# A change to a kernel

A Trainium2 kernel in raw Bass. Each change is traced through the code before it is run; then its result is given, and at the end why.

## The inputs

From the reference program:

~~~python
kernel_name = 'mk_prb_d2_jaxref_r4_c920f0'
~~~

The reference program's inputs, by name, type and shape:

~~~text
L0_attn_x: float32 [8, 512, 256]
L0_attn_W_in: float32 [1024, 256]
L0_attn_conv_w: float32 [512, 1, 4]
L0_attn_conv_b: float32 [512]
L0_attn_W_xproj: float32 [48, 512]
L0_attn_W_dt: float32 [512, 16]
L0_attn_b_dt: float32 [512]
L0_attn_A_log: float32 [512, 16]
L0_attn_D_param: float32 [512]
L0_attn_W_out: float32 [256, 512]
L0_ffn_w_gate: float32 [704, 256]
L0_ffn_w_up: float32 [704, 256]
L0_ffn_w_down: float32 [256, 704]
L1_attn_w_qkv: float32 [768, 256]
L1_attn_b_qkv: float32 [768]
L1_attn_w_out: float32 [256, 256]
L1_attn_b_out: float32 [256]
L1_ffn_wqkv: float32 [2, 256, 1536]
L1_ffn_q_scale: float32 [2, 64]
L1_ffn_k_scale: float32 [2, 64]
L1_ffn_wo: float32 [2, 512, 256]
L1_ffn_ln_g: float32 [2, 256]
L1_ffn_ln_b: float32 [2, 256]
L1_ffn_w1: float32 [2, 256, 1364]
L1_ffn_b1: float32 [2, 1364]
L1_ffn_w2: float32 [2, 682, 256]
L1_ffn_b2: float32 [2, 256]
~~~

## The kernel

This version passes the check below. Parts that the changes do not touch are left out, as marked.

~~~python
from contextlib import ExitStack
import numpy as np
import concourse.bass as bass
from concourse import mybir
ALU = mybir.AluOpType
ACT = mybir.ActivationFunctionType
F32 = mybir.dt.float32
BF16 = mybir.dt.bfloat16
U32 = mybir.dt.uint32
AX = mybir.AxisListType
P = 128
EXPONENT = 0x7F800000
# ... lines 13 to 17 left out
    def at(self, it, k):
        assert 0 <= k <= self.per, (k, self.per)
        return it * self.per + k + 1
# ... lines 21 to 25 left out
        self.sem, self.s, self.eng, self.it, self.k = sem, sem.s, eng, 0, 0
    def turn(self, it):
        self.it, self.k = it, 0
    def at(self, k):
        return self.sem.at(self.it, k)
# ... lines 31 to 40 left out
def fp4_steps(dve, st, src, out, blk, work, p, n):
    g = n // 16
    amax, scale, inv = blk[0:p, 0, 0:g], blk[0:p, 1, 0:g], blk[0:p, 2, 0:g]
# ... lines 44 to 62 left out
def fp4_part(dve, st, rows, blk, work, p, n, part):
    g = n // 16
    amax, scale, inv = blk[0:p, 0, 0:g], blk[0:p, 1, 0:g], blk[0:p, 2, 0:g]
# ... lines 66 to 80 left out
def mamba_and_fp4_ffn(nc, io, W, x1_dram, bc_dram, NB):
    T, D, DI, NS, R, I = 512, 256, 512, 16, 16, 704
    TT, DC, IC = T // P, D // P, DI // P
# ... lines 84 to 86 left out
    GROUPS = NS // NG
# ... lines 88 to 92 left out
    XQ, TURN_XQ, TAKE_XQ = [11, 15, 18], 29, 30
# ... lines 94 to 115 left out
    with ExitStack() as ctx:
# ... lines 117 to 126 left out
        cols = sb("cols", [P, 3, IC])
# ... lines 128 to 162 left out
        ps_t = ctx.enter_context(nc.psum_tensor("ps_t", [P, 512], F32))
        ps_o = ps_t[:, :].rearrange("p (t d) -> p t d", t=2)
# ... lines 165 to 180 left out
        w_turned = ctx.enter_context(nc.semaphore("a_w_turned"))
        w_copied = ctx.enter_context(nc.semaphore("a_w_copied"))
        w_steps = S("a_w_steps", 3 * (FP4_STEPS + 1), "dve")
        s_zero = ctx.enter_context(nc.semaphore("a_zeroed"))
        s_aneg = ctx.enter_context(nc.semaphore("a_negA"))
# ... lines 186 to 234 left out
        stored = W["a_stored"]
        sems["sp"].append(stored)
# ... lines 237 to 254 left out
        def _(sp):
# ... lines 256 to 300 left out
            def tail(b):
                sp.wait_ge(x1_ready.s, x1_ready.at(b, 2))
                sp.dma_start(x1_dram[b].rearrange("(t p) d -> p t d", p=P), xr[:, :, :]).then_inc(stored.s, 16)
# ... lines 304 to 308 left out
            def body(b, prev, more, more2):
                for s in range(-2, SCANS):
# ... lines 311 to 328 left out
                    if s == STORE + 2:
                        sp.wait_ge(stored.s, stored.at(b, 0))
# ... lines 331 to 344 left out
        def _(pool):
# ... lines 346 to 357 left out
            def prepare(n, s):
                if s == NORM[0]:
                    pool.wait_ge(x_steps.s, x_steps.at(n, 2 * TT + 1))
                    pool.wait_ge(xn_ready.s, xn_ready.at(n, 0))
                    pool.tensor_tensor(veps[:, :], mv[:, :, 1], eps[:, :], ALU.add).then_inc(g_steps.s, 1)
# ... lines 363 to 366 left out
                for t in range(TT):
                    if s == NORM[t] and (not isinstance(n, int) or n not in (0, NB)):
                        pool.tensor_scalar(xn[:, t, :], xn[:, t, :], mv[:, t, 0:1], rstd[:, t:t + 1],
                                           ALU.subtract, ALU.mult).then_inc(xn_ready.s, 1)
# ... lines 371 to 383 left out
            def add_delta(m, c):
                pool.wait_ge(soft.s, soft_at(m, "ln", c))
                pool.tensor_tensor(delta[:, c, :], delta[:, c, :], xin[:, c, 3:], ALU.add).then_inc(delta_ready.s, 1)
            def weigh_u(b, c):
                pool.tensor_tensor(du[:, c % 2, :], delta[:, c, :], u[:, c, :], ALU.mult).then_inc(du_ready.s, 1)
# ... lines 389 to 442 left out
        def _(dve):
# ... lines 444 to 456 left out
            def negative():
                dve.wait_ge(s_aneg, 1 + 5 * IC)
                dve.tensor_scalar(a_neg[:, :, :], a_neg[:, :, :], -1.0, None, ALU.mult).then_inc(s_aneg, 1)
            def normalise(n):
                dve.wait_ge(g_steps.s, g_steps.at(n, 2))
                for t in range(TT):
                    dve.tensor_scalar(xn[:, t, :], xn[:, t, :], mv[:, t, 0:1], rstd[:, t:t + 1],
                                      ALU.subtract, ALU.mult).then_inc(xn_ready.s, 1)
# ... lines 465 to 470 left out
            def prepare(n, s):
# ... lines 472 to 481 left out
                if s in XQ:
                    part = XQ.index(s)
# ... lines 484 to 491 left out
            def gate_y(b, c):
# ... lines 493 to 498 left out
                dve.tensor_tensor(y[:, c, :], ps_y[:, :], z[:, c, :], ALU.mult).then_inc(y_ready.s, 1)
            def ffn(b, s, prev, more):
                for t in range(TT):
                    begin = (HIDDEN if more else HIDDEN_L)[t]
                    if begin <= s < begin + 3:
                        rows, blk = h[:, HB[t], :], blk_h[:, HB[t], :, :]
                        if s == begin:
# ... lines 506 to 513 left out
                            dve.tensor_tensor(rows.rearrange("p (a n) -> p a n", a=2), ps_p[:, :, 0:HALF],
                                              sg[:, :].rearrange("p (a n) -> p a n", a=2), ALU.mult).then_inc(h_ready.s, 1)
                            dve.wait_ge(h_ready.s, h_ready.at(b, t + 1))
                        part = s - begin
# ... lines 518 to 537 left out
            def body(b, prev, more):
                flat = lambda ap: ap.rearrange("p n t -> p (n t)")
                for s in range(SCANS):
# ... lines 541 to 555 left out
                    dve.tensor_tensor(tile, h_all, bcC[:, s % ROWS, :, :], ALU.mult).then_inc(weighed.s, 1)
            batches(dve, first, body, tail)
        @block.scalar
        def _(act):
# ... lines 560 to 577 left out
            def softplus(m, c):
# ... lines 579 to 583 left out
                act.activation(xin[:, c, 3:], ps_t[:, :], ACT.Abs, bias=cols[:, 1, c:c + 1]).then_inc(soft.s, 1)
                act.activation(delta[:, c, :], ps_t[:, :], ACT.Relu, bias=cols[:, 1, c:c + 1]).then_inc(soft.s, 1)
# ... lines 586 to 604 left out
            def prepare(n, s):
# ... lines 606 to 623 left out
                for c in range(IC):
                    if s == U[c]:
# ... lines 626 to 634 left out
                        act.activation(to, ps_p[:, c % 2, :], ACT.Silu, bias=cols[:, 0, c:c + 1]).then_inc(u_ready.s, 1)
# ... lines 636 to 668 left out
            def take_x1(b, i):
                act.wait_ge(x1_sum.s, x1_sum.at(b, i + 1))
                act.activation(xr[:, 2 * i:2 * i + 2, :], ps_o, ACT.Copy).then_inc(x1_ready.s, 1)
# ... lines 672 to 685 left out
            def ffn(b, s, more):
                take_half(b, s, 0, more)
                if s == (TAKE_SUM if more else TAKE_SUM_L):
                    act.wait_ge(ffn_sum.s, ffn_sum.at(b, 1))
                    act.activation(xr[:, 0:2, :], ps_o, ACT.Copy).then_inc(ffn_ready.s, 1)
# ... lines 691 to 699 left out
            def first(n):
# ... lines 701 to 704 left out
                for c in range(IC):
# ... lines 706 to 709 left out
                    act.activation(u[:, c, :], X_BANKS[c], ACT.Silu, bias=cols[:, 0, c:c + 1]).then_inc(u_ready.s, 1)
# ... lines 711 to 718 left out
                for c in range(3):
                    act.wait_ge(dt_proj.s, dt_proj.at(n, c + 1))
                    act.activation(xin[:, c, 3:], DT_BANKS[c], ACT.Abs, bias=cols[:, 1, c:c + 1]).then_inc(soft.s, 1)
                    act.activation(delta[:, c, :], DT_BANKS[c], ACT.Relu, bias=cols[:, 1, c:c + 1]).then_inc(soft.s, 1)
# ... lines 723 to 1044 left out
def sparse_weights(W):
    D, DC = 256, 2
    w, at = W["gate_up"], 0
# ... lines 1048 to 1054 left out
def load_sparse_weights(eng, io, W):
    D = 256
    w_qkv, w_o, v_bias, o_bias, qk_bias, head_mask = sparse_weights(W)
# ... lines 1058 to 1064 left out
def block_sparse_attention(nc, io, W, x1_dram, xn_dram, base_dram, NB):
    T, D, NH, HD = 512, 256, 16, 16
    TT, DC, G = T // P, D // P, 4
    PARTS = [[(0, 0)], [(0, 1), (0, 2)], [(0, 3), (1, 3)], [(1, 0)], [(1, 1), (1, 2)]]
    QUADS, GROUPS, SLOTS = 5, 10, 3
    with ExitStack() as ctx:
# ... lines 1071 to 1075 left out
        w_qkv, w_o, v_bias, o_bias, qk_bias, head_mask = sparse_weights(W)
        xn, res = W["rows"], W["sum"]
        pair_mask = sb("b_pair_mask", [P, 2])
        row_mask = sb("b_row_mask", [P, 2])
        sixteenths = sb("b_sixteenths", [P, 8])
        ones_row = sb("b_ones_row", [P, 2])
        swap = sb("b_swap", [P, G, 2, HD])
# ... lines 1083 to 1086 left out
        xb = sb("b_xb", [P, TT, D])
# ... lines 1088 to 1100 left out
        o_num = sb("b_o_num", [P, T])
        o_den = sb("b_o_den", [P, T])
        num = sb("b_num", [P, T])
        den = sb("b_den", [P, T])
        inv = sb("b_inv", [P, T])
        oT = sb("b_oT", [P, DC, T])
        ps_s = ctx.enter_context(nc.psum_tensor("b_ps_s", [P, 4, 512], F32))
        ps_t = ctx.enter_context(nc.psum_tensor("b_ps_t", [P, 3, 512], F32))
        ps_o = ctx.enter_context(nc.psum_tensor("b_ps_o", [P, 512], F32))
        s_w = W["b_weights"]
        s_const = ctx.enter_context(nc.semaphore("b_const"))
        s_mask = ctx.enter_context(nc.semaphore("b_mask"))
# ... lines 1113 to 1134 left out
        xb_ready = S("b_xb", 1, "pool")
# ... lines 1136 to 1143 left out
        pv_done = S("b_pv", DC * QUADS, "pe")
        first_out = S("b_first_out", DC, "act")
        o_ready = S("b_o_ready", DC, "pool")
        out_parts = S("b_out_parts", DC, "dve")
        inv_ready = S("b_inv_ready", DC, "dve")
        inv_swapped = S("b_inv_swapped", DC, "pe")
        oT_ready = S("b_oT_ready", DC, "dve")
        out_done = S("b_out", 1, "pe")
        res_ready = S("b_res_ready", 1, "dve")
        xn_stored = S("b_xn_stored", 16, "sp")
        stored = W["b_stored"]
        sems["sp"].append(stored)
        x_in = S("b_x_in", 16, "sp")
        xb_in = S("b_xb_in", 16, "sp")
        v_steps = S("b_v_steps", TT, "dve")
        ticks = S("b_ticks", 1, "dve")
        mv_ready = S("b_mv", TT, "dve")
        g_steps = S("b_g_steps", 1, "pool")
# ... lines 1162 to 1167 stand in the diff
        def query_heads(k):
            return (0, 1) if k % 2 == 0 else (2, 3)
        def key_heads(k):
            return (2, 3) if k % 2 == 0 else (0, 1)
        def pair_of(m, k):
            return (1, 1, 0, 1, 0, 1, 0, 1, 0, 1)[k] if m else (1, 1, 1, 0, 1, 0, 1, 1, 0, 1)[k]
# ... lines 1174 to 1186 left out
        def _(sp):
# ... lines 1188 to 1195 left out
            def load_xb(n):
                sp.wait_ge(res_ready.s, res_ready.at(n, 0))
                sp.dma_start(xb[:, :, :], tiles(x1_dram[n])).then_inc(xb_in.s, 16)
            def put_rows(b):
                sp.wait_ge(res_ready.s, res_ready.at(b, 1))
                sp.dma_start(tiles(base_dram[b]), res[:, :, :]).then_inc(stored.s, 16)
# ... lines 1202 to 1227 left out
        def _(pool):
# ... lines 1229 to 1231 left out
            pool.memset(sixteenths[:, :], 0.0).then_inc(s_const, 1)
            pool.memset(swap[:, :, :, :], 0.0).then_inc(s_const, 1)
            pool.wait_ge(s_const, 2)
            pool.affine_select(out=sixteenths[:, :], in_=sixteenths[:, :], compare_op=ALU.not_equal, fill=1.0,
                               base=0, pattern=[[-HD, 8]], channel_multiplier=1).then_inc(s_const, 1)
            for f in range(2):
                pool.affine_select(out=swap[:, :, f, :], in_=swap[:, :, f, :], compare_op=ALU.not_equal, fill=1.0,
                                   base=-HD * (1 - f), pattern=[[-2 * HD, G], [-1, HD]], channel_multiplier=1)\
                    .then_inc(s_const, 1)
            pool.memset(negmax[:, :, :, :], 0.0).then_inc(s_const, 1)
# ... lines 1242 to 1244 left out
            last.then_inc(s_const, 1)
            pool.memset(mhalf[:, :], -0.5)
            pool.memset(eps[:, :], LN_EPS).then_inc(s_const, 1)
            pool.wait_ge(s_const, CONSTANTS)
            pool.wait_ge(s_w, 16 * 6)
            pool.wait_ge(s_mask, MASKS)
            def root(n):
                pool.wait_ge(mv_ready.s, mv_ready.at(n, TT))
                pool.tensor_tensor(veps[:, :], mv[:, :, 1], eps[:, :], ALU.add).then_inc(g_steps.s, 1)
                pool.wait_ge(g_steps.s, g_steps.at(n, 1))
                pool.tensor_tensor(rstd[:, :], veps[:, :], mhalf[:, :], ALU.pow).then_inc(rstd_ready.s, 1)
            def add_bias(n):
                pool.wait_ge(xb_in.s, xb_in.at(n, 16))
                pool.tensor_tensor(xb[:, :, :], xb[:, :, :], bc(o_bias[:, :].unsqueeze(1), [P, TT, D]), ALU.add)\
                    .then_inc(xb_ready.s, 1)
            def mask(n, m, e, uses, b):
# ... lines 1261 to 1264 left out
                pool.tensor_scalar(ka[:, m, e, :], raw[:, 1, :], row_mask[:, e:e + 1], ones_row[:, e:e + 1],
                                   ALU.mult, ALU.add).then_inc(masked.s, 1)
# ... lines 1267 to 1273 left out
            def place_v(n, m):
                pool.wait_ge(v_taken.s, v_taken.at(n, 1))
                pool.wait_ge(pv_done.s, pv_done.at(n, 0) if m else pv_done.at(n, 0) - QUADS)
                add_v_bias(m)
            def part_out(b, m):
                pool.wait_ge(first_out.s, first_out.at(b, m + 1))
                pool.wait_ge(out_parts.s, out_parts.at(b, m))
                pool.tensor_tensor(o_num[:, :], o_raw[:, :], bc(row_mask[:, 0:1], [P, T]), ALU.mult)
                pool.tensor_scalar(o_den[:, :], o_raw[:, :], row_mask[:, 1:2], None, ALU.mult).then_inc(o_ready.s, 1)
# ... lines 1283 to 1310 left out
        def _(dve):
# ... lines 1312 to 1314 left out
            dve.wait_ge(s_const, CONSTANTS)
            dve.tensor_tensor(pair_mask[:, :], head_mask[:, 0:2], head_mask[:, 2:4], ALU.add).then_inc(s_mask, 1)
# ... lines 1317 to 1319 left out
            dve.tensor_scalar(row_mask[:, :], pair_mask[:, :], 4.0, None, ALU.mult).then_inc(s_mask, 1)
# ... lines 1321 to 1331 left out
            def norm(n):
                dve.wait_ge(rstd_ready.s, rstd_ready.at(n, 1))
                dve.wait_ge(xn_stored.s, xn_stored.at(n, 0))
                for t in range(TT):
                    dve.tensor_scalar(xn[:, t, :], x_sb[:, t, :], mv[:, t, 0:1], rstd[:, t:t + 1],
                                      ALU.subtract, ALU.mult).then_inc(xn_ready.s, 1)
# ... lines 1338 to 1354 left out
            def add_maxima(n, m):
                dve.wait_ge(max_turned.s, max_turned.at(n, m + 1))
                dve.wait_ge(masked.s, masked.at(n, 2 * m + 2))
                for e in range(2):
                    dve.scalar_tensor_tensor(qa[:, m, e, :], ps_s[:, 0, :], ones_row[:, e:e + 1], qa[:, m, e, :],
                                             ALU.mult, ALU.add).then_inc(qa_ready.s, 1)
            def take_second_out(b, m):
                dve.wait_ge(pv_done.s, pv_done.at(b, m * QUADS + QUADS))
                dve.wait_ge(o_ready.s, o_ready.at(b, m + 1))
                dve.wait_ge(oT_ready.s, oT_ready.at(b, m))
                dve.scalar_tensor_tensor(num[:, :], ps_o[:, :], row_mask[:, 1:2], o_num[:, :], ALU.mult, ALU.add)
                dve.scalar_tensor_tensor(den[:, :], ps_o[:, :], row_mask[:, 0:1], o_den[:, :], ALU.mult, ALU.add)\
                    .then_inc(out_parts.s, 1)
            def invert(b, m, part):
                cols = slice(part * P, (part + 1) * P)
                if part == 0:
                    dve.wait_ge(out_parts.s, out_parts.at(b, m + 1))
                    dve.wait_ge(inv_swapped.s, inv_swapped.at(b, m))
                last = dve.reciprocal(inv[:, cols], den[:, cols])
                if part == 3:
                    last.then_inc(inv_ready.s, 1)
            def divide(b, m):
                dve.wait_ge(inv_swapped.s, inv_swapped.at(b, m + 1))
                dve.wait_ge(out_done.s, out_done.at(b, 0))
                dve.tensor_tensor(oT[:, m, :], num[:, :], ps_s[:, 0, :], ALU.mult).then_inc(oT_ready.s, 1)
            def take_v(n):
                dve.wait_ge(v_proj.s, v_proj.at(n, 1))
                dve.wait_ge(v_ready.s, v_ready.at(n, 0))
                dve.tensor_copy(v_rows[:, :, :], ps_s[:, 0:2, :].rearrange("p a (t d) -> p (a t) d", t=2)).then_inc(v_taken.s, 1)
            def add_rows(b):
                dve.wait_ge(xb_ready.s, xb_ready.at(b, 1))
                dve.wait_ge(stored.s, stored.at(b, 0))
                dve.wait_ge(out_done.s, out_done.at(b, 1))
                dve.tensor_tensor(res[:, :, :], ps_s[:, 0:2, :].rearrange("p a (t d) -> p (a t) d", t=2), xb[:, :, :], ALU.add)\
                    .then_inc(res_ready.s, 1)
# ... lines 1390 to 1408 left out
            def body(b, prev, more, more2):
                n = b + 1
                for k in range(GROUPS):
                    half(b, 0, k, more)
                    if prev:
                        if k == 0:
                            take_second_out(b - 1, 1)
                        if 2 <= k <= 5:
                            invert(b - 1, 1, k - 2)
                        if k == 7:
                            divide(b - 1, 1)
                    if k == 8:
                        add_maxima(b, 1)
                    if prev and k == 9:
                        add_rows(b - 1)
                for k in range(GROUPS):
                    half(b, 1, k, more)
                    if k == 0:
                        take_second_out(b, 0)
                    if 1 <= k <= 4:
                        invert(b, 0, k - 1)
                    if k == 7:
                        divide(b, 0)
                    if more and k == 5:
                        take_v(n)
                    if more2 and k == 6:
                        statistics(n + 1)
                    if more and k == 8:
                        add_maxima(n, 0)
# ... lines 1438 to 1448 stand in the diff
            seed(act, sems["act"], done_ahead)
            def take_x(n, h, b, use):
                k, half = h // 2, slice(256 * (h % 2), 256 * (h % 2) + 256)
                act.wait_ge(filled.s, used(b, use))
                act.activation(xT[:, k, half], bank(use)[:, 0:256], ACT.Copy).then_inc(emptied.s, 1)
# ... lines 1454 to 1467 left out
            def pt_free(b, m, i, prev):
                if i == 0 and (m or prev):
                    act.wait_ge(pv_done.s, pv_done.at(b, m * QUADS) - 1)
                if i == 1:
                    act.wait_ge(pv_done.s, pv_done.at(b, m * QUADS))
                if i == 3:
                    act.wait_ge(pv_done.s, pv_done.at(b, m * QUADS + 1))
                if i == 4:
                    act.wait_ge(pv_done.s, pv_done.at(b, m * QUADS + 2))
            def take_first_out(b, m):
                act.wait_ge(pv_done.s, pv_done.at(b, m * QUADS + 3))
                act.wait_ge(o_ready.s, o_ready.at(b, m))
                act.activation(o_raw[:, :], ps_o[:, :], ACT.Copy).then_inc(first_out.s, 1)
# ... lines 1481 to 1507 left out
        def _(pe):
# ... lines 1509 to 1521 left out
            def project_qk(n, m, keys, b, use, x_use):
                if keys == 0:
                    pe.wait_ge(emptied.s, used(b, x_use))
                free(b, use)
                at = (DC * keys + m) * P
                for k in range(DC):
                    last = pe.matmul(bank(use), w_qkv[:, k, at:at + P], xT[:, k, :], start=(k == 0), stop=(k == DC - 1))
                last.then_inc(filled.s, 1)
            def project_v(n, ts):
                for t in ts:
                    for k in range(DC):
                        last = pe.matmul(ps_s[:, t // 2, t % 2 * D:t % 2 * D + D], xT[:, k, t * P:(t + 1) * P],
                                         w_qkv[:, k, 2 * D:3 * D], start=(k == 0), stop=(k == DC - 1))
                if ts[-1] == TT - 1:
                    last.then_inc(v_proj.s, 1)
# ... lines 1537 to 1571 left out
            def turn_maxima(n, m):
                pe.wait_ge(max_ready.s, max_ready.at(n, m * GROUPS + GROUPS))
                for t in range(TT):
                    last = pe.transpose(ps_s[:, 0, t * P:(t + 1) * P], negmax[:, m, t, :], ident[:, :])
                last.then_inc(max_turned.s, 1)
            def weigh(b, m, i, uses, b_used):
                pe.wait_ge(emptied.s, used(b_used, uses["p", m, 2 * i + 1, 1]))
                if i == 0:
                    pe.wait_ge(v_ready.s, v_ready.at(b, m + 1))
                    pe.wait_ge(out_parts.s, out_parts.at(b, m))
# ... lines 1582 to 1586 left out
                for n, (q, c) in enumerate(work):
                    e, blk = PARTS[q][c]
                    w = T // len(PARTS[q])
                    for g in range(G):
                        last = pe.matmul(attended(ps_o[rows(g), :], blk), v[:, blk, 8 * m + 2 * g + e, :],
                                         shaped(pt[:, q % SLOTS, g, c * w:(c + 1) * w], blk),
                                         start=(i in (0, 3) and n == 0), stop=(i in (2, 4) and n == len(work) - 1),
                                         skip_group_check=True)
                last.then_inc(pv_done.s, 1)
            def swap_inverse(b, m):
                pe.wait_ge(inv_ready.s, inv_ready.at(b, m + 1))
                pe.matmul(ps_s[:, 0, :], swap[:, :, :, :].rearrange("p g f d -> p (g f d)"), inv[:, :], start=True, stop=True)\
                    .then_inc(inv_swapped.s, 1)
            def project_out(b):
                pe.wait_ge(oT_ready.s, oT_ready.at(b, DC))
                for t in range(TT):
                    for k in range(DC):
                        last = pe.matmul(ps_s[:, t // 2, t % 2 * D:t % 2 * D + D], oT[:, k, t * P:(t + 1) * P], w_o[:, k, :],
                                         start=(k == 0), stop=(k == DC - 1))
                last.then_inc(out_done.s, 1)
            def first():
# ... lines 1608 to 1614 stand in the diff
                    if k >= 2:
                        pe.wait_ge(max_ready.s, max_ready.at(0, k - 1))
                    score(0, 0, k, k % 2)
                    if k in (1, 3):
# ... lines 1619 to 1624 stand in the diff
                pe.wait_ge(max_ready.s, max_ready.at(0, GROUPS + 1))
                score(0, 1, 1, 1)
            def body(b, prev, more, more2):
                n = b + 1
                uses = USES if more else LAST
                for k in range(GROUPS):
# ... lines 1631 to 1643 left out
                    if k == 8:
                        if prev:
                            pe.wait_ge(oT_ready.s, oT_ready.at(b, 0))
# ... lines 1647 to 1649 left out
                    if more:
                        for h in turned_at(0, k):
                            turn_x(n, h, b, uses["x", h])
                        for keys in projected_at(0, k):
                            project_qk(n, 0, keys, b, uses["qk", 0, keys], uses["x", 3])
                    if prev and k == 7:
                        pe.wait_ge(max_ready.s, max_ready.at(b, 2 * GROUPS - 1))
                        swap_inverse(b - 1, 1)
                    if prev and k == 9:
                        pe.wait_ge(qa_ready.s, qa_ready.at(b, 4))
                        project_out(b - 1)
                for k in range(GROUPS):
                    if more:
                        if k == 1:
                            if prev:
                                pe.wait_ge(res_ready.s, res_ready.at(b, 0))
# ... lines 1666 to 1688 left out
                    if more and k == 8:
                        pe.wait_ge(oT_ready.s, oT_ready.at(b, 1))
# ... lines 1691 to 1693 left out
                    if more and k == 4:
                        pe.wait_ge(max_ready.s, max_ready.at(n, 6))
                        project_v(n, (0, 1))
                    if more and k == 5:
                        project_v(n, (2, 3))
                    if more:
                        for keys in projected_at(1, k):
                            project_qk(n, 1, keys, b, uses["qk", 1, keys], uses["x", 3])
                    if k == 7:
# ... lines 1703 to 1711 stand in the diff
    FULL = (JC - 1) * P
    for name, shape in (("c_w_qkv", [P, 2, 3 * INNER]), ("c_w_o", [P, INNER // P, D]), ("c_w_1", [P, 2, 2 * FULL + P]),
                        ("c_w_2", [P, JC, D]), ("c_ln_cols", [P, L, 2, 2]), ("c_b1_cols", [P, L, 2, JC]),
                        ("c_b2_row", [P, L, D]), ("c_b1_tail", [P, L, 2, JC]), ("c_qk_scale", [P, L, 2, HD]),
                        ("c_rot_c0", [P, 4, 2, HD]), ("c_rot_s0", [P, 4, 2, HD]), ("c_mask32", [P, 2 * P]),
                        ("c_x", [P, 4, D])):
        W[name] = ctx.enter_context(nc.sbuf_tensor(name, shape, F32))
    for name in ("c_clear", "c_qkv_in", "c_rest_in", "c_tables"):
        W[name] = ctx.enter_context(nc.semaphore(name))
# ... lines 1721 to 1755 left out
def local_attention_layers(nc, io, W, stream, base_dram, out, NB):
    L, T, D, NH, HD, HID = 2, 512, 256, 8, 64, 682
    TT, DC, IC = T // P, D // P, NH * HD // P
    INNER = NH * HD
    JC = 6
    UNIT = [(qt, [g + p, g + p + 2]) for g, rows in ((0, (0, 1, 2, 3)), (4, (1, 2, 3, 0))) for qt in rows for p in range(2)]
    UNITS = len(UNIT)
    PAIRS = UNITS // 2
    HALF = PAIRS // 2
    AHEAD, TURN_LAG, PV_LAG = 3, 2, 3
    with ExitStack() as ctx:
# ... lines 1767 to 1772 left out
        w_qkv, w_o, w_1, w_2 = W["c_w_qkv"], W["c_w_o"], W["c_w_1"], W["c_w_2"]
# ... lines 1774 to 1790 left out
        q_cos = sb("c_q_cos", [P, 2, 2, INNER])
        q_sin = sb("c_q_sin", [P, 2, 2, INNER])
# ... lines 1793 to 1799 left out
        den = sb("c_den", [P, UNITS, 2])
        inv = sb("c_inv", [P, UNITS, 2])
        tiny = sb("c_tiny", [P, 2, NH])
        down = sb("c_down", [P, P])
        oT = sb("c_oT", [P, IC, T])
# ... lines 1805 to 1814 left out
        ps_s = ctx.enter_context(nc.psum_tensor("c_ps_s", [P, 4, 512], F32))
        ps_t = ctx.enter_context(nc.psum_tensor("c_ps_t", [P, 2, 512], F32))
        ps_o = ctx.enter_context(nc.psum_tensor("c_ps_o", [P, 2, 512], F32))
# ... lines 1818 to 1820 left out
        s_c = ctx.enter_context(nc.semaphore("c_const"))
        rot_ready = ctx.enter_context(nc.semaphore("c_rot_ready"))
# ... lines 1823 to 1833 left out
        raw_ready = S("c_raw", TT, "dve")
        raw_sum = S("c_raw_sum", TT, "pool")
# ... lines 1836 to 1846 left out
        pv_done = S("c_pv", PAIRS, "pe")
        inv_ready = S("c_inv_ready", UNITS, "dve")
        pr_ready = S("c_pr_ready", UNITS, "pool")
        oT_ready = S("c_oT_ready", IC - 1, "act")
# ... lines 1851 to 1868 left out
        stored = S("c_stored", 16, "sp")
# ... lines 1870 to 1893 left out
        def _(sp):
# ... lines 1895 to 1899 left out
            def body(l, b, it, nl, nb):
# ... lines 1901 to 1905 left out
                if nl is not None:
                    sp.wait_ge(x_turned.s, x_turned.at(it, DC))
                    if nl != l:
                        sp.wait_ge(stored.s, stored.at(it - NB + 1, 16))
                    sp.dma_start(x_sb[:, :, :], tiles(stream[nl, nb])).then_inc(x_in.s, 16)
                if l < L - 1:
                    sp.wait_ge(xo_ready.s, xo_ready.at(it, 2))
                    sp.dma_start(fours(stream[l + 1, b]), xo[:, :, :]).then_inc(stored.s, 16)
# ... lines 1914 to 1919 left out
            sp.wait_ge(stored.s, stored.at(L * NB, 0))
        @block.gpsimd
        def _(pool):
# ... lines 1923 to 1933 left out
            def turn_heads(n, t):
                pool.wait_ge(raw_ready.s, raw_ready.at(n, t + 1))
                pool.tensor_tensor(q_cos[:, t % 2, :, :], q_cos[:, t % 2, :, :], q_sin[:, t % 2, :, :], ALU.add)\
                    .then_inc(raw_sum.s, 1)
# ... lines 1938 to 1942 left out
            def scale_heads(n, t):
                pool.wait_ge(rn_ready.s, rn_ready.at(n, t + 1))
                pool.wait_ge(raw_sum.s, raw_sum.at(n, t + 1))
                pool.wait_ge(k_turned.s, k_turned.at(n, 0))
                pool.tensor_tensor(qr[:, t, :, :].rearrange("p a (h d) -> p (a h) d", d=HD),
                                   q_cos[:, t % 2, :, :].rearrange("p a (h d) -> p (a h) d", d=HD),
                                   bc(rn[:, :, :].rearrange("p a h -> p (a h)").unsqueeze(2), [P, 2 * NH, HD]), ALU.mult)\
                    .then_inc(qr_ready.s, 1)
            def scale_rows(it, u):
                w = P * nk(u)
                rows = pr[:, u % 6, 0:2 * w].rearrange("p (h n) -> p h n", h=2)
                pool.wait_ge(inv_ready.s, inv_ready.at(it, u + 1))
                pool.tensor_tensor(rows, rows, bc(inv[:, u, :].unsqueeze(2), [P, 2, w]), ALU.mult)\
                    .then_inc(pr_ready.s, 1)
            def residual(l, it):
# ... lines 1958 to 1960 left out
                ins = pool.tensor_tensor(xa2[:, :, :], xa[:, :, :], bc(b2_row[:, l, :].unsqueeze(1), [P, TT, D]), ALU.add)
                ins.then_inc(g_steps.s, 1)
                pool.wait_ge(g_steps.s, g_steps.at(it, 2))
                if l == L - 1:
                    pool.wait_ge(base_in.s, base_in.at(it - (L - 1) * NB, 16))
                    pool.tensor_tensor(xa2[:, :, :], xa2[:, :, :], xo[:, :, :], ALU.add).then_inc(xa2_ready.s, 1)
                else:
                    pool.sem_inc(xa2_ready.s, 1)
            def root(it):
                pool.wait_ge(mv_ready.s, mv_ready.at(it, TT))
                pool.tensor_tensor(veps[:, :], mv[:, :, 1], eps[:, :], ALU.add).then_inc(g_steps.s, 1)
                pool.wait_ge(g_steps.s, g_steps.at(it, 1))
# ... lines 1973 to 1979 stand in the diff
                n, more = it + 1, nl is not None
                for u in range(UNITS):
                    scale_rows(it, u)
                if more:
                    turn_heads(n, 0)
                    inverse_norms(n, 0)
                    scale_heads(n, 0)
                    turn_heads(n, 1)
                    inverse_norms(n, 1)
                root(it)
                if more:
                    scale_heads(n, 1)
                    turn_heads(n, 2)
# ... lines 1993 to 1995 left out
                if more:
                    turn_heads(n, 3)
# ... lines 1998 to 2001 left out
        def _(dve):
# ... lines 2003 to 2009 left out
            for l in range(L):
                every = lambda ap: bc(ap.unsqueeze(1), [P, TT, 2, ap.shape[2]])
                dve.tensor_tensor(rot_c[:, l, :, :, :], rot_c0[:, :, :, :], every(qk_scale[:, l, :, :]), ALU.mult)\
                    .then_inc(rot_ready, 1)
                dve.tensor_tensor(rot_s[:, l, :, :, 0:H2], rot_s0[:, :, :, 0:H2], every(qk_scale[:, l, :, H2:HD]), ALU.mult)\
                    .then_inc(rot_ready, 1)
                dve.tensor_tensor(rot_s[:, l, :, :, H2:HD], rot_s0[:, :, :, H2:HD], every(qk_scale[:, l, :, 0:H2]), ALU.mult)\
                    .then_inc(rot_ready, 1)
            def rotate(l, n, t):
# ... lines 2019 to 2025 left out
                for a in range(2):
                    raw = halves(ps_s[:, pair(t) + a, :])
                    dve.tensor_tensor(halves(q_cos[:, t % 2, a, :]), raw,
                                      bc(rot_c[:, l, t, a, :].unsqueeze(1), [P, NH, HD]), ALU.mult)
                    for i in range(2):
                        to, of = slice(i * H2, i * H2 + H2), slice(H2 - i * H2, HD - i * H2)
# ... lines 2032 to 2037 stand in the diff
                dve.tensor_reduce(ss[:, :, :], sq[:, t % 2, :, :].rearrange("p a (h d) -> p a h d", h=NH), AX.X, ALU.add)\
                    .then_inc(ss_raw.s, 1)
                dve.wait_ge(ss_raw.s, ss_raw.at(n, t + 1))
                dve.tensor_tensor(ssc[:, :, :], ss[:, :, :], tiny[:, :, :], ALU.max).then_inc(ss_ready.s, 1)
            def take_k(n, t):
                dve.wait_ge(k_turned.s, k_turned.at(n, t + 1))
                dve.tensor_copy(kT[:, :, t * P:(t + 1) * P], ps_t[:, 1, :].rearrange("p (c n) -> p c n", c=IC))\
                    .then_inc(kT_ready.s, 1)
            def masked_maximum(it, u):
# ... lines 2047 to 2049 left out
                for i in range(2):
                    cols = slice(i * w, (i + 1) * w)
                    last = dve.tensor_tensor_reduce(ps_s[:, u % 4, cols], ps_s[:, u % 4, cols],
                                                    mask32[:, 2 * P - w:2 * P], -1.0, 3.0e38, ALU.add, ALU.min,
                                                    negmax[:, u, i:i + 1])
                last.then_inc(max_ready.s, 1)
            def inverse(it, u):
                dve.wait_ge(exp_ready.s, exp_ready.at(it, u + 1))
                dve.reciprocal(inv[:, u, :], den[:, u, :]).then_inc(inv_ready.s, 1)
            def take_p(it, u):
                w = 2 * P * nk(u)
                dve.wait_ge(p_turned.s, p_turned.at(it, u + 1))
                if u >= 8:
                    dve.wait_ge(pv_done.s, pv_done.at(it, u // 2 - 3))
# ... lines 2064 to 2073 stand in the diff
                    if u < 4:
                        inverse(it, u)
            def body(l, b, it, nl, nb):
                n, more = it + 1, nl is not None
                take_p(it, 0)
                for s in range(AHEAD, PAIRS + TURN_LAG):
                    if s <= PAIRS:
                        inverse(it, 2 * s - 2)
                    if s == HALF + PV_LAG:
                        dve.wait_ge(pv_done.s, pv_done.at(it, HALF))
                        dve.wait_ge(wo_done.s, wo_done.at(it, 0))
                        dve.tensor_copy(fours(oT[:, 1, :]), ps_o[:, 1, :].rearrange("q (p t) -> q p t", t=TT)).then_inc(oT_second.s, 1)
# ... lines 2086 to 2092 left out
                if more:
                    for t in range(2):
                        rotate(nl, n, t)
                        squares(n, t)
# ... lines 2097 to 2100 left out
                for half in (slice(P, D), slice(0, P)):
                    dve.tensor_tensor(xa[:, :, half], ps_x[:, :, half], xr[:, :, half], ALU.add).then_inc(xa_ready.s, 1)
# ... lines 2103 to 2115 left out
                for t in range(TT):
                    for half, src in enumerate((xa[:, t, 0:P], xa[:, t - 1, P:D] if t else xsh)):
                        dve.tensor_scalar(hn[:, t, half * P:(half + 1) * P], src, mv[:, t, 0:1], rstd[:, t:t + 1],
                                          ALU.subtract, ALU.mult).then_inc(hn_ready.s, 1)
# ... lines 2120 to 2124 left out
                for j in range(JC):
                    m = jj(j)
                    dve.wait_ge(gl_ready.s, gl_ready.at(it, j + 1))
                    dve.scalar_tensor_tensor(hid[0:m, j, :], ag(j, 0)[0:m, :], b1_cols[0:m, l, 0, j:j + 1],
                                             gl[0:m, j % 2, :], ALU.add, ALU.mult).then_inc(hid_ready.s, 1)
# ... lines 2130 to 2137 left out
                dve.wait_ge(stored.s, stored.at(it, 0))
                for half in range(2):
# ... lines 2140 to 2144 left out
                    ts = slice(2 * half, 2 * half + 2)
                    dve.wait_ge(y_done.s, y_done.at(it, half + 1))
                    dve.tensor_tensor(xo[:, ts, :], ps_y[:, ts, :], xa2[:, ts, :], ALU.add).then_inc(xo_ready.s, 1)
# ... lines 2148 to 2150 left out
        def _(act):
# ... lines 2152 to 2154 left out
            def take_x(n):
                for k in range(DC):
                    act.wait_ge(x_turned.s, x_turned.at(n, k + 1))
                    act.activation(xT[:, k, k:k + T], ps_s[:, k, :], ACT.Copy).then_inc(xT_ready.s, 1)
            def square(n, t):
                act.wait_ge(q_proj.s, q_proj.at(n, t + 1))
                act.wait_ge(ss_raw.s, ss_raw.at(n, max(t - 1, 0)))
                for a in range(2):
                    last = act.activation(sq[:, t % 2, a, :], ps_s[:, pair(t) + a, :], ACT.Square)
                last.then_inc(sq_ready.s, 1)
            def take_v(n, t):
                act.wait_ge(v_proj.s, v_proj.at(n, t + 1))
                act.activation(v[:, t, :, 0:HD], halves(ps_o[:, t % 2, :]), ACT.Copy).then_inc(v_ready.s, 1)
            def take_o(it, g):
                act.wait_ge(pv_done.s, pv_done.at(it, (g + 1) * HALF))
                if g == 0:
                    act.wait_ge(wo_done.s, wo_done.at(it, 0))
                for i in range(2 if g else 1):
                    act.activation(fours(oT[:, 2 * g + i, :]), ps_o[:, i, :].rearrange("q (p t) -> q p t", t=TT), ACT.Copy).then_inc(oT_ready.s, 1)
            def exponents(it, u):
# ... lines 2175 to 2178 left out
                for i in range(2):
                    last = act.activation(pr[:, u % 6, i * w:(i + 1) * w], ps_s[:, u % 4, i * w:(i + 1) * w],
                                          ACT.Exp, scale=-1.0, bias=negmax[:, u, i:i + 1], accum_out=den[:, u, i:i + 1])
                last.then_inc(exp_ready.s, 1)
            def take_second_p(it, s):
# ... lines 2184 to 2186 left out
                if s >= 4:
                    act.wait_ge(pv_done.s, pv_done.at(it, s - 3))
                act.activation(pt[:, u % 8, 0:w], ps_t[:, 1, 0:w], ACT.Copy).then_inc(pt_second.s, 1)
            def take_q(n, t):
                act.wait_ge(q_turned.s, q_turned.at(n, t + 1))
                act.activation(qT[:, :, t * P:(t + 1) * P], ps_t[:, 0, :].rearrange("p (c n) -> p c n", c=IC), ACT.Copy)\
                    .then_inc(qT_ready.s, 1)
            def first(it):
                take_x(it)
# ... lines 2196 to 2203 stand in the diff
            def body(l, b, it, nl, nb):
                n, more = it + 1, nl is not None
                take_second_p(it, 0)
                for s in range(AHEAD, PAIRS):
                    exponents(it, 2 * s)
                    take_second_p(it, s - TURN_LAG)
# ... lines 2210 to 2221 left out
                if l == L - 1:
                    act.wait_ge(stored.s, stored.at(it, 0))
# ... lines 2224 to 2252 left out
                if l == L - 1:
                    act.wait_ge(xo_ready.s, xo_ready.at(it, 2))
                    act.dma_start(out[b].rearrange("(p t) d -> p t d", p=P), xo[:, :, :]).then_inc(stored.s, 16)
            layers(act, first, body)
        @block.tensor
        def _(pe):
# ... lines 2259 to 2264 left out
            def turn_x(n):
                for k in range(DC):
                    turn(ps_s[:, k, :], x_sb, k).then_inc(x_turned.s, 1)
            def project_qk(n, t):
                if t >= 2:
                    pe.wait_ge(raw_ready.s, raw_ready.at(n, t - 1))
                for a in range(2):
                    for k in range(DC):
                        last = pe.matmul(ps_s[:, pair(t) + a, :], xT[:, k, t * P:(t + 1) * P],
                                         w_qkv[:, k, a * INNER:(a + 1) * INNER], start=(k == 0), stop=(k == DC - 1))
                last.then_inc(q_proj.s, 1)
            def project_v(n, t):
                if t >= 2:
                    pe.wait_ge(v_ready.s, v_ready.at(n, t - 1))
                for k in range(DC):
                    last = pe.matmul(ps_o[:, t % 2, :], xT[:, k, t * P:(t + 1) * P], w_qkv[:, k, 2 * INNER:3 * INNER],
                                     start=(k == 0), stop=(k == DC - 1))
                last.then_inc(v_proj.s, 1)
            def turn_qk(n, t):
                pe.wait_ge(qr_ready.s, qr_ready.at(n, t + 1))
                if t:
                    pe.wait_ge(qT_ready.s, qT_ready.at(n, t))
                    pe.wait_ge(kT_ready.s, kT_ready.at(n, t))
                for a in range(2):
                    for c in range(IC):
                        last = pe.transpose(ps_t[:, a, c * P:(c + 1) * P], qr[:, t, a, c * P:(c + 1) * P],
                                            W["ident"][:, :])
                    last.then_inc((k_turned if a else q_turned).s, 1)
# ... lines 2293 to 2317 left out
            def weigh(it, s):
# ... lines 2319 to 2324 left out
                if s == HALF:
                    pe.wait_ge(oT_ready.s, oT_ready.at(it, 1))
                    pe.wait_ge(oT_second.s, oT_second.at(it, 1))
                for i in range(2):
                    for k in range(nk(us[0])):
                        for u in us:
# ... lines 2331 to 2333 left out
                            last = pe.matmul(ps_o[64 * p:64 * p + 64, i, qt * P:(qt + 1) * P],
                                             v[:, qt - nk(u) + 1 + k, h, :], pt[:, u % 8, at:at + P],
                                             start=(s % HALF == 0 and k == 0), stop=(s % HALF == HALF - 1 and k == nk(u) - 1),
                                             skip_group_check=True)
                last.then_inc(pv_done.s, 1)
            def down_rows(it, ts):
                for t in ts:
                    for j in range(JC):
                        if t == 0 and j >= JC - 2:
                            pe.wait_ge(hid_ready.s, hid_ready.at(it, j + 1))
                        last = pe.matmul(ps_y[:, t, :], hid[:, j, t * P:(t + 1) * P], w_2[:, j, :],
                                         start=(j == 0), stop=(j == JC - 1))
                if t % 2:
                    last.then_inc(y_done.s, 1)
            def first(it):
# ... lines 2349 to 2360 stand in the diff
                    score(it, s)
            def body(l, b, it, nl, nb):
                n, more = it + 1, nl is not None
                turn_p(it, 0)
                for s in range(AHEAD, PAIRS + PV_LAG):
                    if s < PAIRS:
# ... lines 2367 to 2373 left out
                    if s == PAIRS + PV_LAG - 1 and more:
# ... lines 2375 to 2377 left out
                        project_qk(n, 0)
                    if s >= PV_LAG:
                        weigh(it, s - PV_LAG)
                if more:
                    project_qk(n, 1)
                pe.wait_ge(oT_ready.s, oT_ready.at(it, IC - 1))
                pe.wait_ge(rest_in, 16 * 7 * (l + 1))
                for t in range(TT):
                    for c in range(IC):
                        last = pe.matmul(ps_x[:, t, :], oT[:, c, t * P:(t + 1) * P], w_o[:, c, :],
                                         start=(c == 0), stop=(c == IC - 1))
                last.then_inc(wo_done.s, 1)
                if more:
                    project_v(n, 0)
                    project_v(n, 1)
                pe.wait_ge(xa_ready.s, xa_ready.at(it, 2))
                pe.matmul(xsh, down[:, :], xa[:, TT - 1, P:D], start=True, stop=True).then_inc(shifted.s, 1)
                if more:
                    project_qk(n, 2)
                    project_v(n, 2)
# ... lines 2398 to 2404 left out
                for j in range(JC):
# ... lines 2406 to 2409 left out
                    elif more:
                        pe.wait_ge(raw_ready.s, raw_ready.at(n, TT - 1 + j))
# ... lines 2412 to 2431 left out
def build(nc, io, out, NB):
# ... lines 2433 to 2436 left out
    with ExitStack() as ctx:
# ... lines 2438 to 2440 left out
        W["b_weights"] = ctx.enter_context(nc.semaphore("b_weights"))
# ... lines 2442 to 2473 left out
    half = np.arange(0, d, 2, dtype=f)
# ... lines 2475 to 2502 left out
~~~

## The check

Each version is built for the chip and then run in the instruction-level simulator with its race detector on. The run must end, and the outputs must be finite and agree with the reference within bounds. A version can fail by a data race, a semaphore race, a deadlock, NaN or inf, wrong values, a read of memory that it has not written, or a refusal by the build. The simulator fills memory that was never written with NaN and refuses most reads of bytes that still belong to an earlier tile. The race detector takes semaphore waits and drains, with what follows from them, as order. Queue order serves between TensorE's matmuls and transposes, except in the row-tile case below; on another engine it does not order a compute instruction's write after an earlier compute instruction's read, whatever the distance. It also counts as data races, when nothing orders them, two engines on one PSUM bank and 32-partition quadrant, reads included; two matmuls from different row tiles of one tiling mode into one bank and quadrant; and two Pool instructions in which different Q7 cores both read or both write the same 16 partitions, the cores being counted from each operand's start partition. A wait on an engine's compute instruction covers its earlier compute instructions. Most reads of SBUF or PSUM bytes last written under another tensor's name are refused, padding included.

## Change 1, to the kernel above

~~~diff
--- before.py
+++ after.py
@@ -1162,6 +1162,10 @@
         rstd_ready = S("b_rstd", 1, "pool")
         done_ahead = (x_in, v_steps, ticks, mv_ready, g_steps, rstd_ready, xn_ready, v_proj, v_taken)
         CONSTANTS, MASKS = 8, 3
+        s_last_inv = ctx.enter_context(nc.semaphore("b_last_inv"))
+        s_last_swapped = ctx.enter_context(nc.semaphore("b_last_swapped"))
+        s_last_oT = ctx.enter_context(nc.semaphore("b_last_oT"))
+        s_last_out = ctx.enter_context(nc.semaphore("b_last_out"))
         block = ctx.enter_context(nc.Block())
         def rows(g):
             return slice(32 * g, 32 * g + 32)
@@ -1438,11 +1442,37 @@
                     if more2 and k == 9:
                         norm(n + 1)
             def last(b):
-                take_second_out(b, 1)
-                for part in range(4):
-                    invert(b, 1, part)
-                divide(b, 1)
-                add_rows(b)
+                cols = lambda t: slice(t * P, (t + 1) * P)
+                dve.wait_ge(pv_done.s, pv_done.at(b, DC * QUADS))
+                dve.wait_ge(o_ready.s, o_ready.at(b, DC))
+                dve.wait_ge(oT_ready.s, oT_ready.at(b, 1))
+                dve.scalar_tensor_tensor(den[:, :], ps_o[:, :], row_mask[:, 0:1], o_den[:, :], ALU.mult, ALU.add)\
+                    .then_inc(out_parts.s, 1)
+                dve.wait_ge(out_parts.s, out_parts.at(b, DC))
+                def invert_part(t):
+                    dve.reciprocal(inv[:, cols(t)], den[:, cols(t)]).then_inc(s_last_inv, 1)
+                def divide_part(t):
+                    dve.wait_ge(s_last_swapped, t + 1)
+                    dve.tensor_tensor(oT[:, 1, cols(t)], num[:, cols(t)], ps_s[:, 0, cols(t)], ALU.mult).then_inc(s_last_oT, 1)
+                invert_part(0)
+                dve.scalar_tensor_tensor(num[:, :], ps_o[:, :], row_mask[:, 1:2], o_num[:, :], ALU.mult, ALU.add)\
+                    .then_inc(s_last_inv, 1)
+                invert_part(1)
+                dve.wait_ge(s_last_inv, 2)
+                divide_part(0)
+                invert_part(2)
+                divide_part(1)
+                invert_part(3)
+                dve.wait_ge(xb_ready.s, xb_ready.at(b, 1))
+                dve.wait_ge(stored.s, stored.at(b, 0))
+                divide_part(2)
+                divide_part(3)
+                for half in range(2):
+                    ts = slice(2 * half, 2 * half + 2)
+                    dve.wait_ge(s_last_out, half + 1)
+                    add = dve.tensor_tensor(res[:, ts, :], ps_s[:, 2 + half, :].rearrange("p (t d) -> p t d", t=2), xb[:, ts, :],
+                                            ALU.add)
+                add.then_inc(res_ready.s, 1)
             batches(dve, first, body, last)
         @block.scalar
         def _(act):
@@ -1608,7 +1638,6 @@
                 for h in range(4):
                     turn_x(0, h, 0, FIRST["x", h])
                 pe.wait_ge(s_w, 16 * 6)
-                pe.wait_ge(s_const, CONSTANTS)
                 for keys in range(2):
                     project_qk(0, 0, keys, 0, FIRST["qk", 0, keys], FIRST["x", 3])
                 for k in range(GROUPS):
@@ -1619,6 +1648,7 @@
                         project_first_v(k // 2)
                     if k in (4, 6):
                         project_qk(0, 1, k // 2 - 2, 0, FIRST["qk", 1, k // 2 - 2], FIRST["x", 3])
+                pe.wait_ge(s_const, CONSTANTS)
                 pe.wait_ge(max_ready.s, max_ready.at(0, GROUPS - 1))
                 turn_maxima(0, 0)
                 score(0, 1, 0, 1)
@@ -1703,9 +1733,24 @@
                         pe.wait_ge(*((max_ready.s, max_ready.at(n, 9)) if more else (res_ready.s, res_ready.at(b, 0))))
                         swap_inverse(b, 0)
             def last(b):
+                def out_part(t, k):
+                    return pe.matmul(ps_s[:, 2 + t // 2, t % 2 * D:t % 2 * D + D], oT[:, k, t * P:(t + 1) * P], w_o[:, k, :],
+                                     start=(k == 0), stop=(k == DC - 1), skip_group_check=True)
+                pe.wait_ge(oT_ready.s, oT_ready.at(b, 1))
+                for t in range(TT):
+                    out_part(t, 0)
                 weigh(b, 1, 4, LAST, b)
-                swap_inverse(b, 1)
-                project_out(b)
+                for t in range(TT):
+                    pe.wait_ge(s_last_inv, t + 1 + (t > 0))
+                    pe.matmul(ps_s[:, 0, t * P:(t + 1) * P], swap[:, :, :, :].rearrange("p g f d -> p (g f d)"),
+                              inv[:, t * P:(t + 1) * P], start=True, stop=True).then_inc(s_last_swapped, 1)
+                    if t:
+                        pe.wait_ge(s_last_oT, t)
+                        last = out_part(t - 1, 1)
+                        if t == 2:
+                            last.then_inc(s_last_out, 1)
+                pe.wait_ge(s_last_oT, TT)
+                out_part(TT - 1, 1).then_inc(s_last_out, 1)
             batches(pe, first, body, last)
 def local_attention_weights(nc, ctx, W):
     D, JC, HID, INNER, HD, L = 256, 6, 682, 512, 64, 2
@@ -1973,7 +2018,6 @@
                 pool.tensor_tensor(rstd[:, :], veps[:, :], mhalf[:, 0:TT], ALU.pow).then_inc(rstd_ready.s, 1)
             def first(it):
                 for t in range(TT):
-                    turn_heads(it, t)
                     inverse_norms(it, t)
                     scale_heads(it, t)
             def body(l, b, it, nl, nb):
@@ -2032,6 +2076,10 @@
                         last = dve.tensor_tensor(halves(q_sin[:, t % 2, a, :])[:, :, to], raw[:, :, of],
                                                  bc(rot_s[:, l, t, a, to].unsqueeze(1), [P, NH, H2]), ALU.mult)
                 last.then_inc(raw_ready.s, 1)
+            def sum_heads(n, t):
+                dve.wait_ge(raw_ready.s, raw_ready.at(n, t + 1))
+                dve.tensor_tensor(q_cos[:, t % 2, :, :], q_cos[:, t % 2, :, :], q_sin[:, t % 2, :, :], ALU.add)\
+                    .then_inc(raw_sum.s, 1)
             def squares(n, t):
                 dve.wait_ge(sq_ready.s, sq_ready.at(n, t + 1))
                 dve.wait_ge(rn_ready.s, rn_ready.at(n, t))
@@ -2064,10 +2112,12 @@
                 dve.tensor_copy(pt[:, u % 8, 0:w], ps_t[:, u % 2, 0:w]).then_inc(pt_ready.s, 1)
             def first(it):
                 for t in range(TT):
+                    squares(it, t)
                     rotate(0, it, t)
-                    squares(it, t)
-                    if t:
-                        take_k(it, t - 1)
+                    sum_heads(it, t)
+                    if t >= 2:
+                        take_k(it, t - 2)
+                take_k(it, TT - 2)
                 take_k(it, TT - 1)
                 for u in range(2 * AHEAD):
                     masked_maximum(it, u)
@@ -2196,8 +2246,9 @@
                 for t in range(TT):
                     square(it, t)
                     take_v(it, t)
-                    if t:
-                        take_q(it, t - 1)
+                    if t >= 2:
+                        take_q(it, t - 2)
+                take_q(it, TT - 2)
                 take_q(it, TT - 1)
                 for u in range(2 * AHEAD):
                     exponents(it, u)
@@ -2349,12 +2400,14 @@
                 pe.wait_ge(qkv_in, 32)
                 turn_x(it)
                 pe.wait_ge(xT_ready.s, xT_ready.at(it, DC))
-                for t in range(TT + 1):
-                    if t < TT:
-                        project_qk(it, t)
-                        project_v(it, t)
-                    if t:
-                        turn_qk(it, t - 1)
+                for t in range(TT - 1):
+                    project_qk(it, t)
+                    project_v(it, t)
+                turn_qk(it, 0)
+                project_qk(it, TT - 1)
+                project_v(it, TT - 1)
+                for t in range(1, TT):
+                    turn_qk(it, t)
                 pe.wait_ge(qT_ready.s, qT_ready.at(it, TT))
                 pe.wait_ge(kT_ready.s, kT_ready.at(it, TT))
                 for s in range(AHEAD):
~~~

### Trace

1. Hunks in order.
 - Four raw semaphores: `b_last_inv`, `b_last_swapped`, `b_last_oT`, `b_last_out`.
 - The DVE `last(b)` of sparse attention is rewritten in 128-column parts. It touches `den`, `num`, `inv`, `oT[:, 1]`, `ps_o`, `ps_s` banks 0, 2 and 3, and `res`.
 - The PE `wait_ge(s_const, CONSTANTS)` moves from before the first `project_qk` to before `turn_maxima(0, 0)`.
 - PE `last(b)`: k = 0 output products into `ps_s` banks 2 and 3 ahead of `weigh`, then four partial swaps into bank 0 interleaved with the k = 1 products.
 - Local attention, `first` only: `turn_heads` leaves Pool and `sum_heads` on DVE replaces it. `squares` moves before `rotate`, and `take_k`, `take_q` and `turn_qk` run later.

2. DVE start of `last`. `den` is overwritten after `oT_ready.at(b, 1)`. Was the old `den` still being read by `invert(b, 0, 3)`? That reciprocal raised `inv_ready`, PE's `swap_inverse(b, 0)` waited for it, and `divide(b, 0)` waited for `inv_swapped` before raising `oT_ready`. The chain covers old `den`, old `inv` (read by PE) and old `num`. `dve.wait_ge(out_parts.s, out_parts.at(b, DC))` then orders the new `den` before the first reciprocal. This closes.

3. Counts of `s_last_inv`, all from DVE: reciprocal 0 gives 1, `num` gives 2, reciprocal 1 gives 3, reciprocal 2 gives 4, reciprocal 3 gives 5. PE waits for `t + 1 + (t > 0)`: 1, 3, 4, 5. Each value covers the right part. `divide_part(0)` is preceded by `dve.wait_ge(s_last_inv, 2)`, so `num` is complete. The counts close.

4. `s_last_swapped` rises 1 to 4 from PE, and `divide_part(t)` waits for t + 1. `s_last_oT` rises 1 to 4; PE waits for 1, 2, 3 inside the loop and then `TT` = 4. `s_last_out` is raised with `out_part(1, 1)` (at t = 2) and with `out_part(3, 1)`, and DVE waits for 1 and 2.
 Is there a cycle? PE at t = 1 needs reciprocal 1, which DVE issues before `divide_part(0)`. PE at t = 2 needs reciprocal 2, issued between the first two divisions. PE at t = 3 needs reciprocal 3, issued before `divide_part(2)`. No cycle.

5. Bank 0 of `ps_s` during that exchange. Every partial swap writes `ps_s[:, 0, t * P:(t + 1) * P]`, and every division reads `ps_s[:, 0, cols(t)]`. The columns are disjoint but the bank is one (512 fp32), and both sides span all four quadrants. Is the read of part 0 ordered against the write of part 1?
 - PE: swap 0, then `pe.wait_ge(s_last_inv, 3)`, then swap 1, and only then `pe.wait_ge(s_last_oT, 1)`.
 - DVE: reciprocal 1 (value 3), wait for `s_last_inv` 2, wait for `s_last_swapped` 1, `divide_part(0)`.
 Swap 1 depends on reciprocal 1, which is before the division. The division depends on swap 0, which is before swap 1. Neither waits for the other: the wait for `s_last_oT` 1 comes after swap 1, and `divide_part(0)` needs only the first swap. A PE write and a DVE read of bank 0 are therefore unordered. The Trainium skill's page "PSUM — Partial Sum Buffer" says that two engines on the same bank and quadrant collide even at disjoint columns, and asks for guarding by bank and quadrant.

6. Middle and last trips of the same loop. Swap 2 comes after `s_last_oT` 1 and `s_last_inv` 4, while `divide_part(1)` needs swap 1 and follows reciprocal 2: unordered again. Swap 3 comes after `s_last_oT` 2 and `s_last_inv` 5, while `divide_part(2)` waits only for `s_last_swapped` 3: unordered too. `divide_part(3)` follows swap 3, and no later PE write to bank 0 appears in `last`. Three pairs are open, with no other wait between them.

7. Banks 2 and 3 in PE `last`. The early loop runs `out_part(t, 0)` with `start=True` for t = 0, 1, 2, 3. Products 0 and 1 share bank 2 (columns 0:256 and 256:512); 2 and 3 share bank 3. Does the start of t = 1 leave t = 0's bits alone? The same PSUM page says that the first-matmul flag clears the written bits of the whole 2 KiB bank on the quadrants written. After t = 1, the bits of columns 0:256 are clear although the data remain. `out_part(0, 1)` has `start=False`, finds them clear and overwrites. Its result lacks the k = 0 term. The same happens to t = 2 through the start of t = 3. Token tiles 0 and 2 of the last batch get only half of the output projection. `skip_group_check=True` removes a check, not this effect. This is a certain value error in `res`, which is stored as the base.

8. Are banks 2 and 3 free when the early products write them? PE waits only for `oT_ready.at(b, 1)`; the wait on `emptied` in `weigh` comes later. The definition of `bank(use)` is left out, so this stays undecided. The final additions read bank 2 after `s_last_out` 1 while PE may write bank 3: different banks. `add.then_inc(res_ready.s, 1)` sits on the second addition and covers the first.

9. The moved `s_const` wait. The constants in `swap` are read by PE only in swaps that follow the new wait. Whether `score` reads anything else written under `s_const` rests partly on left-out lines. Pool fills `ka` through `mask`, after `pool.wait_ge(s_const, CONSTANTS)`. Nothing printed fails here.

10. Local attention `first`. DVE runs squares 0, rotate 0, sum 0, squares 1 and so on. `squares` waits for `sq_ready`, so ACT's reads of the `pair(t)` banks finish before `rotate` reads them. Pool's `scale_heads` waits for `raw_sum`, now raised by DVE. In `body`, Pool raises it again, but only after `raw_ready` of the next iteration, which follows DVE's sums.
 PE projects 0, 1, 2, turns 0, projects 3, then turns 1 to 3. `project_qk(3)` needs `raw_ready` 2, available after rotate 1. ACT's `take_q(0)` follows square 2 and precedes square 3, and PE's `turn_qk(0)` does not need square 3. DVE's `take_k(0)` follows sum 2 and needs the same turn. No cycle is visible. The guard of `q_cos` for t = 2 lies in left-out `rotate` lines, so it is not judged.

11. Weighing. Two faults are firm. The bank 0 collision in steps 5 and 6 exists on every schedule as a missing order. It is met while the sparse-attention tail runs. The lost k = 0 products of step 7 are also certain, but they show only when outputs are compared. The race detector counts a PE write and a DVE read in one bank and quadrant as a data race, so that report should come first. The forecast is a data race between partial swap t + 1 and `divide_part(t)` in `ps_s` bank 0, with wrong values behind it.

Verdict before the run: it fails with a data race (chance of passing: 2 in 100).

### Result

The version failed with a data race.

~~~text
PsumBankConflict: PSUM bank conflict (core 0): PE WRITE(b_ps_s) and the earlier DVE READ(b_ps_s) both use PSUM bank 0, partitions 0-31, and nothing orders them: the earlier instruction is DVE instruction #1406 and engine PE is only synchronized with DVE instructions through #1405.
Prior Instruction I-5819 : DVE TensorTensor wait:S[b_last_swapped]>=1 out=[dt.float32@b_oT_set+512:[[1024, 128], [1, 128]]] in=[dt.float32@b_num_set:[[512, 128], [1, 128]], dt.float32@b_ps_s_set:[[2048, 128], [1, 128]]] op=AluOpType.mult  update:S[b_last_oT]++1
Current Instruction I-7994 :  PE Matmult wait:S[b_last_inv]>=3 out=[dt.float32@b_ps_s_set+128:[[2048, 128], [1, 128]]] in=[dt.float32@b_inv_set+128:[[512, 128], [1, 128]], dt.float32@b_swap_set:[[128, 128], [1, 128]]] start_tensor_calc=True stop_tensor_calc=True tile_size=(128, 128) tile_position=(0, 0)  update:S[b_last_swapped]++1
~~~

## Trying a fix

Step 5 found it: I-7994, partial swap 1, is PE's write; DVE #1406, I-5819, is `divide_part(0)`, and PE has synchronized only through #1405. Step 6 covers swaps 2 and 3. Step 7's lost products also need mending. Alternating banks 0 and 1 separates each unordered pair.

~~~diff
--- before.py
+++ after.py
@@ -1454,5 +1454,5 @@
                 def divide_part(t):
                     dve.wait_ge(s_last_swapped, t + 1)
-                    dve.tensor_tensor(oT[:, 1, cols(t)], num[:, cols(t)], ps_s[:, 0, cols(t)], ALU.mult).then_inc(s_last_oT, 1)
+                    dve.tensor_tensor(oT[:, 1, cols(t)], num[:, cols(t)], ps_s[:, t % 2, cols(t)], ALU.mult).then_inc(s_last_oT, 1)
                 invert_part(0)
                 dve.scalar_tensor_tensor(num[:, :], ps_o[:, :], row_mask[:, 1:2], o_num[:, :], ALU.mult, ALU.add)\
@@ -1736,5 +1736,5 @@
                 def out_part(t, k):
                     return pe.matmul(ps_s[:, 2 + t // 2, t % 2 * D:t % 2 * D + D], oT[:, k, t * P:(t + 1) * P], w_o[:, k, :],
-                                     start=(k == 0), stop=(k == DC - 1), skip_group_check=True)
+                                     start=(k == 0 and t % 2 == 0), stop=(k == DC - 1), skip_group_check=True)
                 pe.wait_ge(oT_ready.s, oT_ready.at(b, 1))
                 for t in range(TT):
@@ -1743,5 +1743,5 @@
                 for t in range(TT):
                     pe.wait_ge(s_last_inv, t + 1 + (t > 0))
-                    pe.matmul(ps_s[:, 0, t * P:(t + 1) * P], swap[:, :, :, :].rearrange("p g f d -> p (g f d)"),
+                    pe.matmul(ps_s[:, t % 2, t * P:(t + 1) * P], swap[:, :, :, :].rearrange("p g f d -> p (g f d)"),
                               inv[:, t * P:(t + 1) * P], start=True, stop=True).then_inc(s_last_swapped, 1)
                     if t:
~~~

Swap t + 1 and `divide_part(t)` now use different banks. Swap 2 returns to bank 0 after `s_last_oT` 1, swap 3 to bank 1 after 2. One start per output bank keeps both k = 0 products. Bank 1 was also written by the old tail, and `oT_ready.at(b, 1)` follows `add_rows(b - 1)`. The left-out guards in local attention, such as that of `q_cos`, remain the main risk. A pass is likely. Chance of passing: 87 in 100.

The patched version stopped with an error in the simulator.

~~~text
RuntimeError: Attempt to update semaphore #168 c_stored but uncleared and last updated by a_x1
~~~

### A second try, on top of the first

The bank conflict no longer shows; the run now stops at semaphore #168. The message says that `c_stored` updates it, that `a_x1` updated it last, and that it was not cleared between. Change 1 creates four more semaphores in the middle stage: `b_last_inv`, `b_last_swapped`, `b_last_oT` and `b_last_out`. The kernel before the change does not have them and passes, so likely the later stage's numbers moved and `c_stored` took one that `a_x1` had used. The repair here restores the old count of semaphores. `inv_ready`, `inv_swapped`, `oT_ready` and `out_done` have the same raising engines and, in the printed code, no further raise in `last`. On entry they stand at `at(b, 1)`, and `out_done` at `at(b, 0)`. Adding each partial count to that base names the same events. Clearing only #168 could leave other reused numbers.

~~~diff
--- before.py
+++ after.py
@@ -1163,8 +1163,5 @@
         done_ahead = (x_in, v_steps, ticks, mv_ready, g_steps, rstd_ready, xn_ready, v_proj, v_taken)
         CONSTANTS, MASKS = 8, 3
-        s_last_inv = ctx.enter_context(nc.semaphore("b_last_inv"))
-        s_last_swapped = ctx.enter_context(nc.semaphore("b_last_swapped"))
-        s_last_oT = ctx.enter_context(nc.semaphore("b_last_oT"))
-        s_last_out = ctx.enter_context(nc.semaphore("b_last_out"))
+        s_last_inv, s_last_swapped, s_last_oT, s_last_out = inv_ready.s, inv_swapped.s, oT_ready.s, out_done.s
         block = ctx.enter_context(nc.Block())
         def rows(g):
@@ -1453,5 +1450,5 @@
                     dve.reciprocal(inv[:, cols(t)], den[:, cols(t)]).then_inc(s_last_inv, 1)
                 def divide_part(t):
-                    dve.wait_ge(s_last_swapped, t + 1)
+                    dve.wait_ge(s_last_swapped, inv_swapped.at(b, 1) + (t + 1))
                     dve.tensor_tensor(oT[:, 1, cols(t)], num[:, cols(t)], ps_s[:, t % 2, cols(t)], ALU.mult).then_inc(s_last_oT, 1)
                 invert_part(0)
@@ -1459,5 +1456,5 @@
                     .then_inc(s_last_inv, 1)
                 invert_part(1)
-                dve.wait_ge(s_last_inv, 2)
+                dve.wait_ge(s_last_inv, inv_ready.at(b, 1) + 2)
                 divide_part(0)
                 invert_part(2)
@@ -1470,5 +1467,5 @@
                 for half in range(2):
                     ts = slice(2 * half, 2 * half + 2)
-                    dve.wait_ge(s_last_out, half + 1)
+                    dve.wait_ge(s_last_out, out_done.at(b, 0) + (half + 1))
                     add = dve.tensor_tensor(res[:, ts, :], ps_s[:, 2 + half, :].rearrange("p (t d) -> p t d", t=2), xb[:, ts, :],
                                             ALU.add)
@@ -1742,13 +1739,13 @@
                 weigh(b, 1, 4, LAST, b)
                 for t in range(TT):
-                    pe.wait_ge(s_last_inv, t + 1 + (t > 0))
+                    pe.wait_ge(s_last_inv, inv_ready.at(b, 1) + (t + 1 + int(t > 0)))
                     pe.matmul(ps_s[:, t % 2, t * P:(t + 1) * P], swap[:, :, :, :].rearrange("p g f d -> p (g f d)"),
                               inv[:, t * P:(t + 1) * P], start=True, stop=True).then_inc(s_last_swapped, 1)
                     if t:
-                        pe.wait_ge(s_last_oT, t)
+                        pe.wait_ge(s_last_oT, oT_ready.at(b, 1) + t)
                         last = out_part(t - 1, 1)
                         if t == 2:
                             last.then_inc(s_last_out, 1)
-                pe.wait_ge(s_last_oT, TT)
+                pe.wait_ge(s_last_oT, oT_ready.at(b, 1) + TT)
                 out_part(TT - 1, 1).then_inc(s_last_out, 1)
             batches(pe, first, body, last)
~~~

The middle stage again creates as many semaphores as before the change, so `c_stored` should get its old number. The four counts continue from the values reached after the first half, raised by the same engines, so increments beyond an older wait follow the ones it counted. A left-out line that expects the ordinary final totals, or an unseen guard in local attention, could still fail. Neither is suggested by the printed code, so a pass is likely. Chance of passing: 86 in 100.

The patched version passed the check.

The pass confirms the set of edits together; it was not run on a chip. It cures the bank conflict: swap t + 1 and division t keep their overlap in separate banks. Only the four dedicated semaphores are given up. That their creation moved `c_stored` was inferred about left-out lines, and the pass fits it. "Step 7's lost products also need mending" follows from the PSUM page's rule.

## Why change 1 failed

The check's text and the PSUM page of the Trainium skill both count by bank and quadrant, so disjoint columns protect nothing. Before the change, one whole swap came before one whole `divide`, which waited for it, and `project_out` wrote bank 0 only after `oT_ready`. In the patched version the waits for `oT_ready.at(b, 1) + t` hold back the return to each bank.

The second fault is one of semaphore reuse: the simulator refuses an update of a number that another name updated last and nothing cleared. The kernel before the change created four fewer, so its later stage likely got numbers that needed no clearing. That rests on left-out lines; creating the old count again passed.

A chip can be harmed by the bank conflict: the PSUM page says that a TensorE write overlapping a VectorE read in one bank and quadrant raises `PSUM_COLLISION` and mostly gives the reader wrong data. Not run.

The trace in hindsight. The forecast of the data race was right. Step 5 decided it, and step 6 rightly counted three open pairs. The trace missed the cost of step 1's four new semaphores: once the conflict was gone, the run stopped at a reused semaphore. Step 7's lost products follow from the PSUM page: a second start in a bank and quadrant clears the first group's bits there, and that group's next product then overwrites its partial sum. No printed run reported wrong values, and the patched version changed the start flags along with the rest, so the runs neither confirm nor refute step 7. Step 8 left the freedom of banks 2 and 3 undecided, and steps 9 and 10 rested partly on left-out lines; the pass of the patched version settles these for the simulator only.

To carry over. When a change splits a PSUM handover between TensorE and VectorE into column parts, check each next write against the previous part's read by bank and quadrant, and either find the wait that orders the two or put them in different banks or quadrants. When it leaves two accumulation groups open in one bank and quadrant, only the first matmul issued there may carry the start flag, and the groups must use disjoint columns. When it also creates semaphores, check whether later stages then reuse numbers that nothing cleared.
